# Tick placement of the softplus logarithm in the software-pipelined Mamba and Hadamard-FFN block

A Trainium2 kernel in Tile, reviewed for correctness before it was run.

## The reference

~~~python
import numpy as np
import jax
import jax.numpy as jnp
def _softmax(x, axis=-1):
    return jax.nn.softmax(x, axis=axis)
def _gelu(x):
    return jax.nn.gelu(x, approximate=True)
def _silu(x):
    return jax.nn.silu(x)
def _sigmoid(x):
    return jax.nn.sigmoid(x)
def _layernorm(x, axis=-1, eps=1e-05):
    m = jnp.mean(x, axis=axis, keepdims=True)
    v = jnp.var(x, axis=axis, keepdims=True)
    return (x - m) / jnp.sqrt(v + eps)
def _scatter_add(tgt, idx, src, axis=0):
    return tgt.at[idx].add(src)
def _segment_sum(src, seg, n):
    return jax.ops.segment_sum(src, seg, n)
kernel_name = 'mk_seq_preln_d1_jaxref_r8_28c167'
def setup_inputs(seed: int=0):
    np.random.seed(seed)
    _w = jnp.asarray
    def _L0_attn_setup():
        import jax, jax.numpy as jnp
        import numpy as np
        D_MODEL = 256
        D_INNER = 256
        D_XB = 64
        D_STATE = 32
        DT_RANK = 128
        D_FF = 704
        BATCH = 2
        SEQ = 128
        EPS = 1e-05
        def _rmsnorm(x, w):
            var = jnp.mean(jnp.square(x), axis=-1, keepdims=True)
            return x * jax.lax.rsqrt(var + EPS) * w
        def _selective_scan(x, dt, A, B, C):
            b, l, g, p = x.shape
            n = A.shape[-1]
            def step(h, inp):
                x_t, dt_t, B_t, C_t = inp
                dA = jnp.exp(dt_t[..., None] * A)
                h = dA * h + (dt_t * x_t)[..., None] * B_t[:, :, None, :]
                y = jnp.einsum('bgpn,bgn->bgp', h, C_t)
                return (h, y)
            h0 = jnp.zeros((b, g, p, n), x.dtype)
            xs = tuple((jnp.moveaxis(a, 1, 0) for a in (x, dt, B, C)))
            _, ys = jax.lax.scan(step, h0, xs)
            return jnp.moveaxis(ys, 0, 1)
        def _mamba(u, in_proj_w, dt_proj_w, dt_proj_b, A_log, D_param, out_proj_w):
            b, l, _ = u.shape
            zxbcdt = u @ in_proj_w.T
            splits = np.cumsum([D_INNER, D_XB, D_XB, D_INNER]).tolist()
            z, x, Bc, Cc, dt_raw = jnp.split(zxbcdt, splits, axis=-1)
            dt = jax.nn.softplus(dt_raw @ dt_proj_w.T + dt_proj_b)
            g = D_INNER // D_STATE
            g_kv = D_XB // D_STATE
            rep = g // g_kv
            x = jnp.repeat(x.reshape(b, l, g_kv, D_STATE), rep, axis=2)
            Bm = jnp.repeat(Bc.reshape(b, l, g_kv, D_STATE), rep, axis=2)
            Cm = Cc.reshape(b, l, g, D_STATE)
            A = -jnp.exp(A_log).reshape(g, D_STATE, D_STATE)
            dt = dt.reshape(b, l, g, D_STATE)
            y = _selective_scan(x, dt, A, Bm, Cm).reshape(b, l, D_INNER)
            y = y + x.reshape(b, l, D_INNER) * D_param
            y = y * jax.nn.silu(z)
            return y @ out_proj_w.T
        def _forward(hidden_states, in_proj_w, dt_proj_w, dt_proj_b, A_log, D_param, out_proj_w, gate_w, up_w, down_w, norm1_w, norm2_w):
            h = hidden_states + _mamba(_rmsnorm(hidden_states, norm1_w), in_proj_w, dt_proj_w, dt_proj_b, A_log, D_param, out_proj_w)
            xn = _rmsnorm(h, norm2_w)
            mlp = jax.nn.silu(xn @ gate_w.T) * (xn @ up_w.T) @ down_w.T
            return h + mlp
        key = jax.random.key(seed)
        ks = jax.random.split(key, 8)
        s = lambda k, shape, scale=0.02: jax.random.normal(k, shape, jnp.float32) * scale
        proj_dim = 2 * D_INNER + 2 * D_XB + DT_RANK
        return {'hidden_states': jax.random.normal(ks[0], (BATCH, SEQ, D_MODEL), jnp.float32), 'in_proj_w': s(ks[1], (proj_dim, D_MODEL)), 'dt_proj_w': s(ks[2], (D_INNER, DT_RANK)), 'dt_proj_b': jnp.full((D_INNER,), -4.6, jnp.float32), 'A_log': jnp.log(jnp.tile(jnp.arange(1, D_STATE + 1, dtype=jnp.float32), (D_INNER, 1))), 'D_param': jnp.ones((D_INNER,), jnp.float32), 'out_proj_w': s(ks[3], (D_MODEL, D_INNER)), 'gate_w': s(ks[4], (D_FF, D_MODEL)), 'up_w': s(ks[5], (D_FF, D_MODEL)), 'down_w': s(ks[6], (D_MODEL, D_FF)), 'norm1_w': jnp.ones((D_MODEL,), jnp.float32), 'norm2_w': jnp.ones((D_MODEL,), jnp.float32)}
    _L0_attn_in = _L0_attn_setup()
    def _L0_ffn_setup():
        import jax, jax.numpy as jnp
        import numpy as np
        B, S, D, H = (4, 256, 256, 1024)
        def fwht(x):
            orig_shape = x.shape
            n = orig_shape[-1]
            x = x.reshape(-1, n)
            h = 1
            while h < n:
                xb = x.reshape(-1, n // (2 * h), 2, h)
                a = xb[:, :, 0, :]
                b = xb[:, :, 1, :]
                x = jnp.stack([a + b, a - b], axis=2).reshape(-1, n)
                h *= 2
            scale = jnp.asarray(1.0 / np.sqrt(n), dtype=x.dtype)
            return (x * scale).reshape(orig_shape)
        key = jax.random.key(seed)
        kx, k1, k2, k3 = jax.random.split(key, 4)
        x = jax.random.normal(kx, (B, S, D), dtype=jnp.float32)
        W1 = jax.random.normal(k1, (H, D), dtype=jnp.float32) * (1.0 / np.sqrt(D))
        W2 = jax.random.normal(k2, (D, H), dtype=jnp.float32) * (1.0 / np.sqrt(H))
        W3 = jax.random.normal(k3, (H, D), dtype=jnp.float32) * (1.0 / np.sqrt(D))
        return {'x': x, 'W1': W1, 'W2': W2, 'W3': W3}
    _L0_ffn_in = _L0_ffn_setup()
    _d = {'L0_attn_hidden_states': _L0_attn_in['hidden_states'], 'L0_attn_in_proj_w': _L0_attn_in['in_proj_w'], 'L0_attn_dt_proj_w': _L0_attn_in['dt_proj_w'], 'L0_attn_dt_proj_b': _L0_attn_in['dt_proj_b'], 'L0_attn_A_log': _L0_attn_in['A_log'], 'L0_attn_D_param': _L0_attn_in['D_param'], 'L0_attn_out_proj_w': _L0_attn_in['out_proj_w'], 'L0_attn_gate_w': _L0_attn_in['gate_w'], 'L0_attn_up_w': _L0_attn_in['up_w'], 'L0_attn_down_w': _L0_attn_in['down_w'], 'L0_attn_norm1_w': _L0_attn_in['norm1_w'], 'L0_attn_norm2_w': _L0_attn_in['norm2_w'], 'L0_ffn_W1': _L0_ffn_in['W1'], 'L0_ffn_W2': _L0_ffn_in['W2'], 'L0_ffn_W3': _L0_ffn_in['W3']}
    _x0 = _d['L0_attn_hidden_states']
    _d['L0_attn_hidden_states'] = jax.random.normal(jax.random.fold_in(jax.random.key(seed), 1), (4, 1024, 256), dtype=_x0.dtype)
    del _x0
    return _d
def reference(L0_attn_hidden_states, L0_attn_in_proj_w, L0_attn_dt_proj_w, L0_attn_dt_proj_b, L0_attn_A_log, L0_attn_D_param, L0_attn_out_proj_w, L0_attn_gate_w, L0_attn_up_w, L0_attn_down_w, L0_attn_norm1_w, L0_attn_norm2_w, L0_ffn_W1, L0_ffn_W2, L0_ffn_W3):
    def _L0_attn_ref(hidden_states, in_proj_w, dt_proj_w, dt_proj_b, A_log, D_param, out_proj_w, gate_w, up_w, down_w, norm1_w, norm2_w):
        import jax, jax.numpy as jnp
        import numpy as np
        D_MODEL = 256
        D_INNER = 256
        D_XB = 64
        D_STATE = 32
        DT_RANK = 128
        D_FF = 704
        BATCH = 2
        SEQ = 128
        EPS = 1e-05
        def _rmsnorm(x, w):
            var = jnp.mean(jnp.square(x), axis=-1, keepdims=True)
            return x * jax.lax.rsqrt(var + EPS) * w
        def _selective_scan(x, dt, A, B, C):
            b, l, g, p = x.shape
            n = A.shape[-1]
            def step(h, inp):
                x_t, dt_t, B_t, C_t = inp
                dA = jnp.exp(dt_t[..., None] * A)
                h = dA * h + (dt_t * x_t)[..., None] * B_t[:, :, None, :]
                y = jnp.einsum('bgpn,bgn->bgp', h, C_t)
                return (h, y)
            h0 = jnp.zeros((b, g, p, n), x.dtype)
            xs = tuple((jnp.moveaxis(a, 1, 0) for a in (x, dt, B, C)))
            _, ys = jax.lax.scan(step, h0, xs)
            return jnp.moveaxis(ys, 0, 1)
        def _mamba(u, in_proj_w, dt_proj_w, dt_proj_b, A_log, D_param, out_proj_w):
            b, l, _ = u.shape
            zxbcdt = u @ in_proj_w.T
            splits = np.cumsum([D_INNER, D_XB, D_XB, D_INNER]).tolist()
            z, x, Bc, Cc, dt_raw = jnp.split(zxbcdt, splits, axis=-1)
            dt = jax.nn.softplus(dt_raw @ dt_proj_w.T + dt_proj_b)
            g = D_INNER // D_STATE
            g_kv = D_XB // D_STATE
            rep = g // g_kv
            x = jnp.repeat(x.reshape(b, l, g_kv, D_STATE), rep, axis=2)
            Bm = jnp.repeat(Bc.reshape(b, l, g_kv, D_STATE), rep, axis=2)
            Cm = Cc.reshape(b, l, g, D_STATE)
            A = -jnp.exp(A_log).reshape(g, D_STATE, D_STATE)
            dt = dt.reshape(b, l, g, D_STATE)
            y = _selective_scan(x, dt, A, Bm, Cm).reshape(b, l, D_INNER)
            y = y + x.reshape(b, l, D_INNER) * D_param
            y = y * jax.nn.silu(z)
            return y @ out_proj_w.T
        def _forward(hidden_states, in_proj_w, dt_proj_w, dt_proj_b, A_log, D_param, out_proj_w, gate_w, up_w, down_w, norm1_w, norm2_w):
            h = hidden_states + _mamba(_rmsnorm(hidden_states, norm1_w), in_proj_w, dt_proj_w, dt_proj_b, A_log, D_param, out_proj_w)
            xn = _rmsnorm(h, norm2_w)
            mlp = jax.nn.silu(xn @ gate_w.T) * (xn @ up_w.T) @ down_w.T
            return h + mlp
        return _forward(hidden_states, in_proj_w, dt_proj_w, dt_proj_b, A_log, D_param, out_proj_w, gate_w, up_w, down_w, norm1_w, norm2_w)
    def _L0_ffn_ref(x, W1, W2, W3):
        import jax, jax.numpy as jnp
        import numpy as np
        B, S, D, H = (4, 256, 256, 1024)
        def fwht(x):
            orig_shape = x.shape
            n = orig_shape[-1]
            x = x.reshape(-1, n)
            h = 1
            while h < n:
                xb = x.reshape(-1, n // (2 * h), 2, h)
                a = xb[:, :, 0, :]
                b = xb[:, :, 1, :]
                x = jnp.stack([a + b, a - b], axis=2).reshape(-1, n)
                h *= 2
            scale = jnp.asarray(1.0 / np.sqrt(n), dtype=x.dtype)
            return (x * scale).reshape(orig_shape)
        up_gate = jnp.einsum('bsd,hd->bsh', x, W1)
        up_lin = jnp.einsum('bsd,hd->bsh', x, W3)
        hidden = jax.nn.silu(up_gate) * up_lin
        hidden = fwht(hidden)
        out = jnp.einsum('bsh,dh->bsd', hidden, W2)
        return out
    x = L0_attn_hidden_states
    x = x + _L0_attn_ref(_layernorm(x, axis=-1), L0_attn_in_proj_w, L0_attn_dt_proj_w, L0_attn_dt_proj_b, L0_attn_A_log, L0_attn_D_param, L0_attn_out_proj_w, L0_attn_gate_w, L0_attn_up_w, L0_attn_down_w, L0_attn_norm1_w, L0_attn_norm2_w)
    x = x + _L0_ffn_ref(_layernorm(x, axis=-1), L0_ffn_W1, L0_ffn_W2, L0_ffn_W3)
    return x
_drawn_inputs = setup_inputs
def setup_inputs(seed=0):
    import zlib
    import numpy as np
    out = dict(_drawn_inputs(seed))
    spreads = {'L0_attn_dt_proj_b': (-4.599999904632568, 0.6),
     'L0_attn_D_param': (1.0, 0.6),
     'L0_attn_norm1_w': (1.0, 0.6),
     'L0_attn_norm2_w': (1.0, 0.6)}
    factors = {'L0_attn_in_proj_w': 5.19,
     'L0_attn_dt_proj_w': 8.0,
     'L0_attn_A_log': 8.0,
     'L0_attn_out_proj_w': 4.884,
     'L0_attn_gate_w': 21.813,
     'L0_attn_up_w': 19.537,
     'L0_attn_down_w': 19.649,
     'L0_ffn_W1': 8.0,
     'L0_ffn_W2': 8.0,
     'L0_ffn_W3': 8.0}
    for name, (base, spread) in spreads.items():
        noise = np.random.default_rng([zlib.crc32(name.encode()), seed]).standard_normal(out[name].shape)
        drawn = base * np.exp(spread * noise) if base else spread * noise
        out[name] = jnp.asarray(drawn.astype(out[name].dtype))
    for name, factor in factors.items():
        out[name] = (out[name] * factor).astype(out[name].dtype)
    return out
~~~

## The kernel before

This version produced NaN or inf:

~~~text
NonfiniteError: dt.float32@da_792_set:[[2048, 128], [1, 512]]_acted has 12740 nonfinite elements, 19.439697265625%
~~~

~~~python
from collections import defaultdict
from contextlib import ExitStack
from functools import partial
import concourse.bass as bass
import concourse.tile as tile
from concourse import mybir
from concourse._compat import with_exitstack
F32 = mybir.dt.float32
AF = mybir.ActivationFunctionType
ALU = mybir.AluOpType
PSUM = bass.MemoryType.PSUM
DRAM = bass.MemoryType.DRAM
P = 128
BATCH, SEQ, DM = 4, 1024, 256
DFF = 704
HID = 1024
T = 512
TT = T // P
EPS = 1e-5
CZ, CXB, CC, CDT = 0, 256, 384, 640
@with_exitstack
def tile_block(ctx: ExitStack, tc: tile.TileContext, a, out):
    nc = tc.nc
    wp = ctx.enter_context(tc.tile_pool(name="w", bufs=1))
    p1 = ctx.enter_context(tc.tile_pool(name="p1", bufs=1))
    p2 = ctx.enter_context(tc.tile_pool(name="p2", bufs=2))
    p3 = ctx.enter_context(tc.tile_pool(name="p3", bufs=3))
    pda = ctx.enter_context(tc.tile_pool(name="pda", bufs=4))
    sm = ctx.enter_context(tc.tile_pool(name="sm", bufs=4))
    dr = ctx.enter_context(tc.tile_pool(name="dr", bufs=2, space=DRAM))
    ps_b = ctx.enter_context(tc.tile_pool(name="ps_b", bufs=1, space=PSUM))
    ps_x = ctx.enter_context(tc.tile_pool(name="ps_x", bufs=1, space=PSUM))
    ps_y = ctx.enter_context(tc.tile_pool(name="ps_y", bufs=1, space=PSUM))
    ps_m = ctx.enter_context(tc.tile_pool(name="ps_m", bufs=4, space=PSUM))
    ctx.enter_context(tc.manual_schedule())
    def dense_psum():
        return ps_m.tile([P, T], F32, tag="dense", name="dense")
    def load(name, shape, src, dtype=F32):
        t = wp.tile(shape, dtype, tag=name, name=name)
        nc.sync.dma_start(out=t, in_=src)
        return t
    def load_x(u):
        u["x"] = p3.tile([P, TT, DM], F32, tag="x", name="x")
        b, c = u["b"], u["c"]
        nc.sync.dma_start(
            out=u["x"], in_=a["x"][b, c * T : (c + 1) * T, :].rearrange("(t p) d -> p t d", p=P)
        )
    us = [{"b": b, "c": c} for b in range(BATCH) for c in range(SEQ // T)]
    load_x(us[0])
    ident = load("ident", [P, P], a["ident"])
    n1 = load("n1", [P, 2], a["n1"])
    win = load("win", [P, 2, 768], a["win"].rearrange("(k p) f -> p k f", p=P))
    dtw = load("dtw", [P, DM], a["dtw"])
    dtb = load("dtb", [P, 2], a["dtb"])
    nega = load("nega", [P, 64], a["alog"])
    n2 = load("n2", [P, 2], a["n2"])
    dpar = load("dpar", [P, 2], a["dpar"])
    rsel = load("rsel", [P, 8, 32], a["rsel"])
    mhalf = wp.tile([P, TT], F32, tag="mhalf", name="mhalf")
    nc.vector.memset(mhalf, -0.5)
    w2h = wp.tile([P, 8, DM], F32, tag="w2h", name="w2h")
    W = {}
    def load_weights():
        W["wo"] = load("wo", [P, 2, DM], a["wo"].rearrange("(k p) f -> p k f", p=P))
        W["wg"] = load("wg", [P, 2, DFF], a["wg"].rearrange("(k p) f -> p k f", p=P))
        W["wu"] = load("wu", [P, 2, DFF], a["wu"].rearrange("(k p) f -> p k f", p=P))
        wd = W["wd"] = wp.tile([P, 6, DM], F32, tag="wd", name="wd")
        nc.sync.dma_start(
            out=wd[:, 0:5, :], in_=a["wd"][0:640, :].rearrange("(k p) f -> p k f", p=P)
        )
        nc.sync.dma_start(out=wd[0:64, 5, :], in_=a["wd"][640:DFF, :])
        W["had"] = load("had", [P, P], a["had"])
        big = W["big"] = p1.tile([P, 8, T], F32, tag="big", name="w2big")
        nc.sync.dma_start(out=big[:, :, 0:DM], in_=a["w2"].rearrange("(k p) f -> p k f", p=P))
    def load_weights2():
        W["w1"] = load("w1", [P, 2, HID], a["w1"].rearrange("(k p) f -> p k f", p=P))
        W["w3"] = load("w3", [P, 2, HID], a["w3"].rearrange("(k p) f -> p k f", p=P))
    load_x(us[1])
    def scale_win():
        for k in range(2):
            nc.vector.tensor_scalar(win[:, k, :], win[:, k, :], n1[:, k : k + 1], None, ALU.mult)
    def scale_weights():
        wo, wg, wu, wd = (W[n] for n in ("wo", "wg", "wu", "wd"))
        nc.vector.tensor_scalar(wo, wo, 0.5, None, ALU.mult)
        for k in range(2):
            nc.vector.tensor_scalar(wg[:, k, :], wg[:, k, :], n2[:, k : k + 1], None, ALU.mult)
            nc.vector.tensor_scalar(wu[:, k, :], wu[:, k, :], n2[:, k : k + 1], None, ALU.mult)
        nc.vector.tensor_scalar(wd[:, 0:5, :], wd[:, 0:5, :], 0.5, None, ALU.mult)
        nc.vector.tensor_scalar(wd[0:64, 5, :], wd[0:64, 5, :], 0.5, None, ALU.mult)
    def hadamard(step):
        big = W["big"]
        src, dst = big[:, :, 0:DM], big[:, :, DM:T]
        if step % 2:
            src, dst = dst, src
        h = 1 << step
        for lo in range(8):
            if lo & h:
                continue
            nc.gpsimd.tensor_tensor(dst[:, lo, :], src[:, lo, :], src[:, lo + h, :], ALU.add)
            nc.gpsimd.tensor_tensor(dst[:, lo + h, :], src[:, lo, :], src[:, lo + h, :], ALU.subtract)
    def hadamard_end(k):
        pw = dense_psum().rearrange("p (k d) -> p k d", k=2)
        for j in range(2):
            nc.tensor.matmul(
                pw[:, j, :], lhsT=W["had"], rhs=W["big"][:, k + j, DM:T], start=True, stop=True
            )
        nc.scalar.mul(w2h[:, k : k + 2, :], pw, 1.0 / 64.0)
    def row_stats(u, src, ts, centred=True):
        if 0 in ts:
            u["mv"] = sm.tile([P, 2, TT], F32, tag="mv", name="mv")
        for t in ts:
            junk = p1.tile([P, DM], F32, tag="junk", name="junk")
            nm, ms = u["mv"][:, 0, t : t + 1], u["mv"][:, 1, t : t + 1]
            if centred:
                nc.scalar.activation(
                    junk, src[:, t, :], AF.Identity, scale=-1.0 / (16 * DM), accum_out=nm
                )
            nc.scalar.activation(
                junk,
                src[:, t, :],
                AF.Square,
                bias=nm if centred else 0.0,
                scale=1.0 / 16,
                accum_out=ms,
            )
    def rsqrt_eps(dst, var):
        nc.gpsimd.tensor_scalar(dst, var, EPS, 1.0, ALU.add, ALU.mult)
        nc.gpsimd.tensor_tensor(dst, dst, mhalf, ALU.pow)
    def scaled_rows(dst, src, scale, bias, ts):
        for t in ts:
            nc.scalar.activation(
                dst[:, t, :],
                src[:, t, :],
                AF.Identity,
                bias=bias[:, t : t + 1] if bias is not None else 0.0,
                scale=scale[:, t : t + 1],
            )
    def transposes(u, src):
        u["pt"] = [dense_psum() for _ in range(2)]
        for k in range(2):
            for t in range(TT):
                nc.tensor.transpose(
                    u["pt"][k][:, t * P : (t + 1) * P], src[:, t, k * P : (k + 1) * P], ident
                )
    def transposed(u, name):
        u[name] = p3.tile([P, 2, T], F32, tag="T", name=name)
        for k in range(2):
            nc.scalar.copy(u[name][:, k, :], u["pt"][k])
    def project(w, col, n, src):
        dst = dense_psum()
        for k in range(2):
            nc.tensor.matmul(
                dst[:n],
                lhsT=w[:, k, col : col + n],
                rhs=src[:, k, :],
                start=(k == 0),
                stop=(k == 1),
            )
        return dst
    todo = defaultdict(lambda: defaultdict(list))
    def at(tick, lane, fn, *args):
        todo[tick][lane].append(partial(fn, *args))
    def run(tick, lane):
        for fn in todo[tick].pop(lane, ()):
            fn()
    def gated(tick, u, dst, wa, wb, col, n, src):
        g = {}
        def pe():
            g["pg"] = project(W[wa], col, n, u[src])
            g["pu"] = project(W[wb], col, n, u[src])
        def act():
            g["th"] = p2.tile([P, T], F32, tag="th", name="th")
            g["up"] = p2.tile([P, T], F32, tag="up", name="up")
            nc.scalar.activation(g["th"][:n], g["pg"][:n], AF.Tanh, scale=0.5)
            nc.scalar.copy(g["up"][:n], g["pu"][:n])
        def dve():
            nc.vector.scalar_tensor_tensor(
                g["th"][:n], g["th"][:n], 1.0, g["pg"][:n], ALU.add, ALU.mult
            )
        def pool():
            nc.gpsimd.tensor_tensor(u[dst[0]][:n, dst[1], :], g["th"][:n], g["up"][:n], ALU.mult)
        at(tick, "PE", pe)
        at(tick + 1, "ACT", act)
        at(tick + 1, "DVE", dve)
        at(tick + 1 + tick % 2, "POOL", pool)
    def add_rows(tick, u, lhs, rhs, per_tick, lane="PE"):
        po = {}
        def pe(t):
            if t % 2 == 0:
                po[t // 2] = dense_psum().rearrange("p (t d) -> p t d", t=2)
            left, right = lhs(), rhs()
            n = len(left)
            for k in range(n):
                nc.tensor.matmul(
                    po[t // 2][:, t % 2, :],
                    lhsT=left[k][:, t * P : (t + 1) * P],
                    rhs=right[k],
                    start=(k == 0),
                    stop=(k == n - 1),
                )
        def add(i):
            hr = u["hr"][:, 2 * i : 2 * i + 2, :]
            nc.vector.tensor_tensor(hr, hr, po[i], ALU.add)
        for t in range(TT):
            at(tick + t // per_tick, lane, pe, t)
            if t % 2:
                at(tick + t // per_tick + 1, "DVE", add, t // 2)
    def pre(u, H):
        s = {}
        def small():
            s["small"] = t = sm.tile([P, 5, TT], F32, tag="s", name="s")
            r1, q, var = t[:, 0, :], t[:, 2, :], u["mv"][:, 1, :]
            rsqrt_eps(r1, var)
            nc.gpsimd.tensor_tensor(q, var, r1, ALU.mult)
            nc.gpsimd.tensor_tensor(q, q, r1, ALU.mult)
            rsqrt_eps(q, q)
        def small_end():
            r1, nm1, q, rr, nmr = (s["small"][:, i, :] for i in range(5))
            nm16 = u["mv"][:, 0, :]
            nc.gpsimd.tensor_tensor(rr, r1, q, ALU.mult)
            nc.gpsimd.tensor_tensor(nmr, nm16, rr, ALU.mult)
            nc.gpsimd.tensor_scalar(nmr, nmr, 16.0, None, ALU.mult)
            nc.gpsimd.tensor_tensor(nm1, nm16, r1, ALU.mult)
            nc.gpsimd.tensor_scalar(nm1, nm1, 16.0, None, ALU.mult)
            u["r1"], u["nm1"], s["rr"], s["nmr"] = r1, nm1, rr, nmr
        def un(ts):
            if 0 in ts:
                s["un"] = p1.tile([P, TT, DM], F32, tag="tok", name="un")
            scaled_rows(s["un"], u["x"], s["rr"], s["nmr"], ts)
        def pe_x():
            s["px"] = project(win, CXB, P, u["ut"])
            s["pr"] = project(win, CDT, P, u["ut"])
        def act_x():
            s["xb"] = p2.tile([P, T], F32, tag="tmp", name="xb")
            nc.scalar.copy(s["xb"], s["px"])
            s["raw"] = p2.tile([P, T], F32, tag="tmp", name="raw")
            nc.scalar.copy(s["raw"], s["pr"])
        def dma_xb():
            u["xbd"] = dr.tile([P, T], F32, tag="xbd", name="xbd")
            nc.sync.dma_start(out=u["xbd"], in_=s["xb"])
        def dma_xr(kv):
            if kv == 0:
                u["xr"] = p2.tile([P, 2, T], F32, tag="xr", name="xr")
            for b in range(4):
                rows = u["xbd"][32 * kv + 8 * b : 32 * kv + 8 * b + 8, :]
                nc.sync.dma_start(
                    out=u["xr"][32 * b : 32 * b + 32, kv, :],
                    in_=rows.unsqueeze(0).broadcast_to([4, 8, T]),
                )
        def pe_dt():
            s["pv"] = [dense_psum() for _ in range(2)]
            for h in range(2):
                nc.tensor.matmul(
                    s["pv"][h], lhsT=dtw[:, h * P : (h + 1) * P], rhs=s["raw"], start=True, stop=True
                )
        def act_v(hs):
            if 0 in hs:
                for n in ("e", "vp", "dt"):
                    s[n] = [p2.tile([P, T], F32, tag=n, name=n) for _ in range(2)]
                u["dtd"] = dr.tile([2, 32, 4, T], F32, tag="dtd", name="dtd")
                u["ud"] = dr.tile([2, 32, 4, T], F32, tag="ud", name="ud")
            for h in hs:
                bias = dtb[:, h : h + 1]
                nc.scalar.activation(s["e"][h], s["pv"][h], AF.Abs, bias=bias)
                nc.scalar.activation(s["vp"][h], s["pv"][h], AF.Relu, bias=bias)
        def act_e(hs):
            for h in hs:
                nc.scalar.activation(s["e"][h], s["e"][h], AF.Exp, scale=-1.0)
        def act_ln(hs):
            for h in hs:
                nc.scalar.activation(s["dt"][h], s["e"][h], AF.Ln, bias=1.0)
        def dve_w(h):
            s["w1m"] = p1.tile([P, T], F32, tag="w1m", name="w1m")
            nc.vector.tensor_scalar(s["w1m"], s["e"][h], 1.0, -1.0, ALU.add, ALU.add)
        def minus_w(h, eng):
            eng.tensor_tensor(s["e"][h], s["e"][h], s["w1m"], ALU.subtract)
        def plus_e(h, eng):
            eng.tensor_tensor(s["dt"][h], s["dt"][h], s["e"][h], ALU.add)
        def make_dt(h, eng):
            dt = s["dt"][h]
            eng.tensor_tensor(dt, dt, s["vp"][h], ALU.add)
        def dma_dt(h):
            nc.sync.dma_start(out=u["dtd"][h].rearrange("m b t -> b m t"), in_=s["dt"][h])
        def make_u(h, eng):
            eng.tensor_tensor(s["e"][h], s["dt"][h], u["xr"][:, h, :], ALU.mult)
        def dma_u(h):
            nc.sync.dma_start(out=u["ud"][h].rearrange("m b t -> b m t"), in_=s["e"][h])
        def pe_c(h):
            s["pc"] = project(win, CC + h * P, P, u["ut"])
        def act_c(h):
            if h == 0:
                u["cd"] = dr.tile([2, P, T], F32, tag="cd", name="cd")
            s["cc"] = p2.tile([P, T], F32, tag="tmp", name="cc")
            nc.scalar.copy(s["cc"], s["pc"])
        def dma_c(h):
            nc.sync.dma_start(out=u["cd"][h], in_=s["cc"])
        def pe_z(h):
            s["pz"] = project(win, CZ + h * P, P, u["ut"])
        def act_z(h):
            if h == 0:
                u["zs"] = p2.tile([P, 2, T], F32, tag="zs", name="zs")
            nc.scalar.activation(u["zs"][:, h, :], s["pz"], AF.Tanh, scale=0.5)
        def dve_z(h):
            zs = u["zs"][:, h, :]
            nc.vector.scalar_tensor_tensor(zs, zs, 1.0, s["pz"], ALU.add, ALU.mult)
        if H == 0:
            at(-45, "ACT", row_stats, u, u["x"], range(TT))
            at(-39, "POOL", small)
            at(-37, "POOL", small_end)
            at(-32, "ACT", un, range(TT))
            at(-30, "PE", lambda: transposes(u, s["un"]))
            at(-30, "ACTend", transposed, u, "ut")
            at(-24, "PE", pe_x)
            at(-23, "ACT", act_x)
            at(-23, "SP", dma_xb)
            at(-22, "SP", dma_xr, 0)
            at(-16, "PE", pe_dt)
            at(-16, "PE", pe_c, 0)
            at(-15, "PE", pe_z, 0)
            at(-15, "ACT", act_v, (0,))
            at(-15, "ACT", act_e, (0,))
            at(-15, "ACT", act_ln, (0,))
            at(-14, "DVE", dve_w, 0)
            for fn in (minus_w, plus_e, make_dt, make_u):
                at(-13, "DVE", fn, 0, nc.vector)
            at(-13, "SP", dma_dt, 0)
            at(-13, "SP", dma_u, 0)
            at(-12, "ACT", act_c, 0)
            at(-12, "ACT", act_v, (1,))
            at(-12, "ACT", act_z, 0)
            at(-11, "DVE", dve_z, 0)
            at(-3, "SP", dma_c, 0)
            at(0, "ACT", act_e, (1,))
            at(0, "ACT", act_ln, (1,))
            at(0, "SP", dma_xr, 1)
        else:
            if H > 32:
                at(H - 54, "SP", load_x, u)
            at(H - 45, "ACTend", lambda: row_stats(u, u["x"], (0, 1)))
            at(H - 43, "ACTend", lambda: row_stats(u, u["x"], (2, 3)))
            at(H - 39, "POOL", small)
            at(H - 37, "POOL", small_end)
            at(H - 32, "ACT", un, (0, 1))
            at(H - 31, "ACT", un, (2, 3))
            at(H - 30, "PE", lambda: transposes(u, s["un"]))
            at(H - 30, "ACTend", transposed, u, "ut")
            at(H - 24, "PE", pe_x)
            at(H - 23, "ACT", act_x)
            at(H - 22, "SP", dma_xb)
            at(H - 20, "SP", dma_xr, 0)
            at(H - 19, "SP", dma_xr, 1)
            at(H - 16, "PE", pe_dt)
            at(H - 16, "PE", pe_c, 0)
            at(H - 15, "PE", pe_z, 0)
            at(H - 15, "ACT", act_v, (0, 1))
            at(H - 14, "ACT", act_c, 0)
            at(H - 14, "ACT", act_e, (0, 1))
            at(H - 14, "ACT", act_z, 0)
            at(H - 13, "ACTend", act_ln, (0, 1))
            at(H - 13, "DVE", dve_w, 0)
            at(H - 13, "DVE", dve_z, 0)
            at(H - 13, "POOL", minus_w, 0, nc.gpsimd)
            at(H - 12, "SP", dma_c, 0)
            at(H - 11, "POOL", plus_e, 0, nc.gpsimd)
            at(H - 11, "POOL", make_dt, 0, nc.gpsimd)
            at(H - 9, "SP", dma_dt, 0)
            at(H - 9, "POOL", make_u, 0, nc.gpsimd)
            at(H - 7, "SP", dma_u, 0)
        at(H - 10, "PE", pe_c, 1)
        at(H - 9, "ACT", act_c, 1)
        at(H - 9, "PE", pe_z, 1)
        at(H - 8, "ACT", act_z, 1)
        at(H - 8, "DVE", dve_z, 1)
        at(H - 1, "SPend", dma_c, 1)
        at(H + 4, "DVE", dve_w, 1)
        at(H + 5, "POOL", minus_w, 1, nc.gpsimd)
        at(H + 5, "POOL", plus_e, 1, nc.gpsimd)
        at(H + 5, "POOL", make_dt, 1, nc.gpsimd)
        at(H + 7, "SP", dma_dt, 1)
        at(H + 7, "POOL", make_u, 1, nc.gpsimd)
        at(H + 9, "SP", dma_u, 1)
    def post(u, E):
        s = {}
        def hr(ts):
            if 0 in ts:
                u["hr"] = p2.tile([P, TT, DM], F32, tag="hr", name="hr")
            scaled_rows(u["hr"], u["x"], u["r1"], u["nm1"], ts)
        def small2():
            t = sm.tile([P, 2, TT], F32, tag="s2", name="s2")
            r3 = t[:, 1, :]
            rsqrt_eps(r3, u["mv"][:, 1, :])
            s["r3"] = r3
        def small3():
            t = sm.tile([P, 2, TT], F32, tag="s2", name="s2")
            nm, r4 = t[:, 0, :], t[:, 1, :]
            nm16, var = u["mv"][:, 0, :], u["mv"][:, 1, :]
            rsqrt_eps(r4, var)
            nc.gpsimd.tensor_tensor(nm, nm16, r4, ALU.mult)
            nc.gpsimd.tensor_scalar(nm, nm, 16.0, None, ALU.mult)
            s["r4"], s["nm"] = r4, nm
        def hn(scale, bias):
            s["tok"] = p1.tile([P, TT, DM], F32, tag="tok", name="hn")
            scaled_rows(s["tok"], u["hr"], s[scale], s[bias] if bias else None, range(TT))
        def big(name):
            u[name] = p1.tile([P, 8, T], F32, tag="big", name=name)
        def store():
            b, c = u["b"], u["c"]
            nc.sync.dma_start(
                out=out[b, c * T : (c + 1) * T, :].rearrange("(t p) d -> p t d", p=P), in_=u["hr"]
            )
        at(E + 3, "ACT", hr, (0, 1))
        at(E + 4, "ACT", hr, (2, 3))
        add_rows(
            E + 3,
            u,
            lambda: [u["yt"][:, k, :] for k in range(2)],
            lambda: [W["wo"][:, k, :] for k in range(2)],
            4,
            "PEend",
        )
        at(E + 5, "ACTend", lambda: row_stats(u, u["hr"], (0, 1), False))
        at(E + 6, "ACTend", lambda: row_stats(u, u["hr"], (2, 3), False))
        at(E + 7, "POOL", small2)
        at(E + 8, "ACT", hn, "r3", None)
        at(E + 9, "PE", lambda: transposes(u, s["tok"]))
        at(E + 9, "ACTend", transposed, u, "ht")
        at(E + 9, "POOL", lambda: nc.gpsimd.tensor_tensor(u["hr"], u["hr"], u["x"], ALU.add))
        at(E + 10, "PE", big, "m")
        sizes = [min(P, DFF - c * P) for c in range(6)]
        for c, n in enumerate(sizes):
            gated(E + 10 + c, u, ("m", c), "wg", "wu", c * P, n, "ht")
        add_rows(
            E + 18,
            u,
            lambda: [u["m"][:n, c, :] for c, n in enumerate(sizes)],
            lambda: [W["wd"][:n, c, :] for c, n in enumerate(sizes)],
            1,
        )
        at(E + 20, "ACTend", lambda: row_stats(u, u["hr"], (0, 1)))
        at(E + 22, "ACTend", lambda: row_stats(u, u["hr"], (2, 3)))
        at(E + 23, "POOL", small3)
        at(E + 24, "ACT", hn, "r4", "nm")
        at(E + 25, "PE", lambda: transposes(u, s["tok"]))
        at(E + 25, "ACTend", transposed, u, "xt")
        at(E + 26, "PE", big, "g")
        for c in range(8):
            gated(E + 26 + c, u, ("g", c), "w1", "w3", c * P, P, "xt")
        add_rows(
            E + 36,
            u,
            lambda: [u["g"][:, c, :] for c in range(8)],
            lambda: [w2h[:, c, :] for c in range(8)],
            1,
        )
        at(E + 41, "SP", store)
    an = nega.rearrange("p (h j b a) -> p h j b a", h=2, j=4, b=4)
    NQ = 16 * len(us)
    qs = [
        {"u": us[q // 16], "h": q // 8 % 2, "j": q // 2 % 4, "g": q % 2, "n": q % 16}
        for q in range(NQ)
    ]
    def spread(s, dst, src):
        m = 8 * s["j"] + 4 * s["g"]
        rows = s["u"][src][s["h"], m : m + 4].rearrange("q b t -> q (b t)")
        nc.sync.dma_start(
            out=dst.rearrange("p b t -> p (b t)"),
            in_=rows.unsqueeze(0).broadcast_to([32, 4, 4 * T]),
        )
    def dma_da(q):
        s = qs[q]
        s["da"] = pda.tile([P, 4, T], F32, tag="da", name="da")
        spread(s, s["da"], "dtd")
    def dma_ub(q):
        s = qs[q]
        s["ub"] = p2.tile([P, 4, T], F32, tag="ub", name="ub")
        spread(s, s["ub"], "ud")
        if s["n"] % 8 == 0:
            u, h = s["u"], s["h"]
            u["br"] = p2.tile([P, T], F32, tag="br", name="br")
            nc.sync.dma_start(
                out=u["br"],
                in_=u["xbd"][64 + 32 * h : 96 + 32 * h, :].unsqueeze(1).broadcast_to([32, 4, T]),
            )
    def dma_cr(q):
        s = qs[q]
        if s["g"]:
            s["cr"] = qs[q - 1]["cr"]
            return
        s["cr"] = p2.tile([P, T], F32, tag="cr", name="cr")
        src = s["u"]["cd"][s["h"], 32 * s["j"] : 32 * s["j"] + 32, :]
        nc.sync.dma_start(out=s["cr"], in_=src.unsqueeze(1).broadcast_to([32, 4, T]))
    def exp(q, b):
        s = qs[q]
        da = s["da"][:, b, :]
        nc.scalar.activation(
            da, da, AF.Exp, scale=an[:, s["h"], s["j"], b, s["g"] : s["g"] + 1]
        )
    def carry_of(s):
        return s["u"]["carry"][:, s["h"], s["j"], :, s["g"]]
    def times_b(q, b0):
        s = qs[q]
        u = s["u"]
        first = s["n"] % 8 == 0 and b0 == 0
        if first:
            u["pb"] = ps_b.tile([P, T], F32, tag="b", name="pb")
            nc.scalar.copy(u["pb"], u["br"])
        s["bx"] = ps_x.tile([P, 2, T], F32, tag="bx", name="bx")
        by = u["br"] if first else u["pb"]
        nc.vector.tensor_tensor(
            s["bx"], s["ub"][:, b0 : b0 + 2, :], by.unsqueeze(1).broadcast_to([P, 2, T]), ALU.mult
        )
    def scan(q, b):
        s = qs[q]
        u = s["u"]
        da = s["da"][:, b, :]
        start = 0.0 if u["c"] == 0 else carry_of(s)[:, b : b + 1]
        nc.vector.tensor_tensor_scan(da, da, s["bx"][:, b % 2, :], start, ALU.mult, ALU.add)
    def times_c(q):
        s = qs[q]
        u = s["u"]
        if u["c"] == 0:
            if s["n"] == 0:
                kept = p2.tile([P, 2, 4, 4, 2], F32, tag="carry", name="carry")
                u["carry"] = us[us.index(u) + 1]["carry"] = kept
            nc.gpsimd.tensor_copy(carry_of(s), s["da"][:, :, T - 1])
        nc.gpsimd.tensor_tensor(
            s["da"], s["da"], s["cr"].unsqueeze(1).broadcast_to([P, 4, T]), ALU.mult
        )
    def sum_states(q):
        s = qs[q]
        u = s["u"]
        first, last = s["n"] % 8 == 0, s["n"] % 8 == 7
        if first:
            u["py"] = ps_y.tile([P, T], F32, tag="y", name="py")
        for b in range(4):
            nc.tensor.matmul(
                u["py"][32 * b : 32 * b + 32, :],
                lhsT=rsel[:, 2 * s["j"] + s["g"], :],
                rhs=s["da"][:, b, :],
                start=first,
                stop=last,
            )
        if last:
            at(2 * q + 4, "DVE", y_dx, u, s["h"])
            at(2 * q + 5, "POOL0", y_z, u, s["h"])
    def y_dx(u, h):
        if h == 0:
            u["yt"] = p3.tile([P, 2, T], F32, tag="T", name="yt")
        nc.vector.scalar_tensor_tensor(
            u["yt"][:, h, :], u["xr"][:, h, :], dpar[:, h : h + 1], u["py"], ALU.mult, ALU.add
        )
    def y_z(u, h):
        nc.gpsimd.tensor_tensor(u["yt"][:, h, :], u["yt"][:, h, :], u["zs"][:, h, :], ALU.mult)
    for k, u in enumerate(us):
        pre(u, 32 * k)
        post(u, 32 * k + 32)
    def weights_ready():
        nc.scalar.activation(nega, nega, AF.Exp)
        nc.vector.tensor_scalar(nega, nega, -1.0, None, ALU.mult)
    at(-31, "ACT", weights_ready)
    at(-34, "DVE", scale_win)
    at(1, "SPend", load_weights)
    at(15, "SPend", load_weights2)
    at(16, "DVE", scale_weights)
    for i in range(3):
        at(11 + 2 * i, "POOL", hadamard, i)
    for i in range(4):
        at(18 + i, "PE", hadamard_end, 2 * i)
    def has(q):
        return 0 <= q < NQ
    tick = min(todo)
    while todo:
        q, half = divmod(tick, 2)
        run(tick, "PE")
        run(tick, "ACT")
        if has(q + 1):
            for b in (2 * half, 2 * half + 1):
                exp(q + 1, b)
        if has(q):
            times_b(q, 2 * half)
            scan(q, 2 * half)
        run(tick, "DVE")
        if has(q):
            scan(q, 2 * half + 1)
        run(tick, "POOL0")
        if half == 0 and has(q - 1):
            times_c(q - 1)
        run(tick, "POOL")
        if half == 1 and has(q - 1):
            sum_states(q - 1)
        run(tick, "PEend")
        run(tick, "ACTend")
        run(tick, "SP")
        if half == 1:
            if has(q + 2):
                dma_ub(q + 2)
            if has(q + 3):
                dma_da(q + 3)
            if has(q + 2):
                dma_cr(q + 2)
        run(tick, "SPend")
        assert not todo[tick], (tick, list(todo[tick]))
        del todo[tick]
        tick += 1
def _laid_out(i):
    import numpy as np
    b, j, r = np.meshgrid(np.arange(4), np.arange(4), np.arange(8), indexing="ij")
    half = (32 * j + 8 * b + r).reshape(-1)
    order = np.concatenate([half, P + half])
    def cols(v):
        return v.reshape(2, P).T
    rsel = np.zeros((32, 4, 8, 32), np.float32)
    for m in range(8):
        for q in range(4):
            rsel[:, q, m, 4 * m + q] = 1.0
    had = np.ones((1, 1), np.float32)
    while had.shape[0] < P:
        had = np.block([[had, had], [had, -had]])
    w = {k.split("_", 2)[2]: v for k, v in i.items()}
    win = w["in_proj_w"].T
    laid = {
        "x": w["hidden_states"],
        "win": np.concatenate([win[:, order], win[:, 256:]], axis=1),
        "dtw": w["dt_proj_w"].T[:, order],
        "dtb": cols(w["dt_proj_b"][order]),
        "alog": w["A_log"].reshape(64, 4, 32).transpose(2, 1, 0).reshape(P, 64),
        "dpar": cols(w["D_param"][order]),
        "wo": w["out_proj_w"].T[order],
        "wg": w["gate_w"].T,
        "wu": w["up_w"].T,
        "wd": w["down_w"].T,
        "n1": cols(w["norm1_w"]),
        "n2": cols(w["norm2_w"]),
        "w1": w["W1"].T,
        "w2": w["W2"].T,
        "w3": w["W3"].T,
        "ident": np.eye(P, dtype=np.float32),
        "rsel": rsel.reshape(P, 8, 32),
        "had": had.astype(np.float32),
    }
    return {k: np.ascontiguousarray(v) for k, v in laid.items()}
def kernel(**inputs):
    import concourse.bacc as bacc
    import numpy as np
    from concourse.bass_utils import run_bass_kernel_spmd
    laid = _laid_out({k: np.asarray(v) for k, v in inputs.items()})
    nc = bacc.Bacc("TRN2", target_bir_lowering=False, num_devices=1)
    aps = {
        k: nc.dram_tensor(f"in_{k}", v.shape, mybir.dt.from_np(v.dtype), kind="ExternalInput").ap()
        for k, v in laid.items()
    }
    out = nc.dram_tensor("out_0", (BATCH, SEQ, DM), F32, kind="ExternalOutput").ap()
    with tile.TileContext(nc) as tc:
        tile_block(tc, aps, out)
    r = run_bass_kernel_spmd(nc, [{f"in_{k}": v for k, v in laid.items()}], core_ids=[0])
    return r.results[0]["out_0"]
~~~

## The change

The kernel runs a pre-normed Mamba block, its gated MLP and a Hadamard-rotated FFN over eight 512-token chunks, with a hand-written table of ticks and lanes that overlaps one chunk's scan with its neighbours' projections. Softplus is built as `relu(v) + ln(1+e) + (e - ((1+e)-1))` with `e = exp(-|v|)`, so that tiny step sizes stay exact under the very large decay rates. The change issues the logarithm of every chunk after the first in the `ACT` lane of tick H-13. It then reads `e` before the Vector and Pool steps of that tick turn `e` into the rounding residue.

~~~diff
--- before.py
+++ after.py
@@ -355,9 +355,9 @@
             at(H - 15, "ACT", act_v, (0, 1))
             at(H - 14, "ACT", act_c, 0)
             at(H - 14, "ACT", act_e, (0, 1))
             at(H - 14, "ACT", act_z, 0)
-            at(H - 13, "ACTend", act_ln, (0, 1))
+            at(H - 13, "ACT", act_ln, (0, 1))
             at(H - 13, "DVE", dve_w, 0)
             at(H - 13, "DVE", dve_z, 0)
             at(H - 13, "POOL", minus_w, 0, nc.gpsimd)
             at(H - 12, "SP", dma_c, 0)
~~~

## The check

The check is the build for the chip, then a run in the instruction-level simulator with its race detector on. The run must end, and the outputs must be finite and agree with the reference within bounds. The ways it can end:

A. it passes
B. a data race: two accesses to the same memory (SBUF, PSUM or DRAM) that nothing orders, a PSUM bank conflict among them
C. a semaphore race: a wait that different increments can meet, or an increment or clear that is not ordered with a wait and can change what the wait sees
D. deadlock or hang: instructions wait on each other for ever, whether the build finds the cycle, the simulator stops, or the run times out
E. NaN or inf turns up in an output or on the way
F. wrong values: finite, but they differ from the reference by more than the check allows
G. a read of memory that was never written or still holds another tile's data, or an access out of bounds
H. the build refuses the kernel: no space, an operand or instruction that the hardware rules do not allow, or a check of the builder such as low-precision accumulation
I. the chip stops the program with an error

## The review, before the run

**The changed line.** Within a tick the order is PE, ACT, DVE, POOL0, POOL, PEend, ACTend, SP, SPend.
- Before, `act_ln` in `ACTend` ran after `minus_w(0)` in POOL, so it took `ln(1 + residue)`. The step size became about the size of the residue plus relu, often slightly negative.
- Decay rates reach 32^8, about 1e12, so `exp` overflowed. The `[[2048, 128], [1, 512]]` pattern in the report is one `da[:, b, :]`.
- Now the order is `act_e` at H-14, `act_ln` at H-13 ACT, `dve_w(0)` at H-13 DVE, `minus_w(0)` at H-13 POOL. `plus_e` and `make_dt` follow at H-11.
- Half 1 gets `dve_w` at H+4 and `minus_w` at H+5, also after the logarithm.
- The sum is non-negative. When 1+e rounds to 1 it equals e. At e = 6.5e-8 it is 1.19e-7 - 5.4e-8.

The move allocates no tile, and every new dependency points backwards in program order.

**Slots, checked with H = 32k.**
- `x`, 3 slots: loaded at H-54, last read at H+41, reused at H+42. Safe.
- `T`, 3 slots: ut H-30..H-9, yt H+18..H+35, ht H+41..H+47, xt H+57..H+65. At most three are live. Safe.
- `e`, `vp`, `dt`: last used by H+9, rewritten from H+17. Safe.
- `w1m`, one slot: read at H-13, rewritten at H+4, read at H+5. Safe.
- `big`: g is read until H+71; the next m starts at H+74. Safe.
- `zs` and `xr` live 49 and 54 ticks of the 64 that two slots give. Safe.

**PSUM.** The `py` sums use four 32-partition slices of one bank. The Trainium skill's PSUM page makes accumulation bits clear per bank and quadrant, so the four `start=first` groups do not disturb each other.

**Layouts.** The channel order 32b+8j+r agrees across `order`, `dtd`, `xr`, `rsel`, `alog` and `wo`. The 0.5 factors for tanh-based silu and the 1/64 Hadamard scale are right.

**Late-bound names in the prologue: least trust.** `act_c(h)` stores its tile under one key, `s["cc"] = p2.tile(...)`. `dma_c(h)` looks up `s["cc"]` when it runs.
- For H > 0: `act_c(0)` H-14, `dma_c(0)` H-12, `act_c(1)` H-9, `dma_c(1)` H-1. Each store sees its own tile.
- For H == 0: `at(-12, "ACT", act_c, 0)`, then the shared `at(H - 9, "ACT", act_c, 1)` at -9, and only then `at(-3, "SP", dma_c, 0)`. By tick -3, `s["cc"]` is the half-1 tile.

`cd[0]` therefore receives C of groups 4 to 7, and `dma_c(1)` at -1 writes the same data to `cd[1]`. The half-0 tile is written and never read. Tile sees a legal, initialised, ordered read, so neither a race nor a NaN is reported.

`dma_cr(0)` at tick -3 and the later `dma_cr` calls for q = 2, 4 and 6 then load the wrong C for q = 0 to 7. In batch 0, tokens 0 to 511, half of the inner channels are contracted with another group's C.

**Size of the error.** x, B and C are around 2.4, and the step size is often above 1. The scan term is roughly dt·x·ΣBC, in the tens to hundreds, while `x*D` is only a few. The wrong half dominates `y` for one eighth of all tokens, far beyond rounding. `carry` does not involve C, so later chunks are unaffected.

The old failure was consistent with chunk 1, the first chunk on the `else` branch. Chunk 0 would have run finite with this defect unseen, and the change does not touch it.

Chances: A 7%, B 2%, C 1%, D 2%, E 5%, F 80%, G 2%, H 1%, I 0%.

Forecast: F

## The result

The version gave wrong values.

~~~text
output 0 (4, 1024, 256): relative error 3.754e-01 (under 2e-2 is asked for); farthest at (0, 109, 119): -2984.02587890625 for 3884.69091796875
~~~

## The repair

A later version passed the same check. Against the failing version:

~~~diff
--- before.py
+++ after.py
@@ -290,10 +290,10 @@
         def act_c(h):
             if h == 0:
                 u["cd"] = dr.tile([2, P, T], F32, tag="cd", name="cd")
-            s["cc"] = p2.tile([P, T], F32, tag="tmp", name="cc")
-            nc.scalar.copy(s["cc"], s["pc"])
+            s["cc", h] = p2.tile([P, T], F32, tag="tmp", name="cc")
+            nc.scalar.copy(s["cc", h], s["pc"])
         def dma_c(h):
-            nc.sync.dma_start(out=u["cd"][h], in_=s["cc"])
+            nc.sync.dma_start(out=u["cd"][h], in_=s["cc", h])
         def pe_z(h):
             s["pz"] = project(win, CZ + h * P, P, u["ut"])
         def act_z(h):
~~~

## Why

**The fault.** It lies in a pair of closures in `pre`. `act_c(h)` stores each half's C tile under one dictionary key, and `dma_c(h)` looks that key up only when it runs:

- `s["cc"] = p2.tile([P, T], F32, tag="tmp", name="cc")`
- `nc.sync.dma_start(out=u["cd"][h], in_=s["cc"])`

This is right only if `dma_c(0)` runs before `act_c(1)`.

**Order of events.** For the chunks with H > 0 the calls run at H-14 `act_c(0)`, H-12 `dma_c(0)`, H-9 `act_c(1)` and H-1 `dma_c(1)`. Each store finds its own tile.

The `H == 0` branch postpones the first store with `at(-3, "SP", dma_c, 0)`. The lines shared by both branches still place `at(H - 9, "ACT", act_c, 1)` at tick -9. The order for chunk 0 is therefore -12 `act_c(0)`, -9 `act_c(1)`, -3 `dma_c(0)`, -1 `dma_c(1)`. At tick -3 `s["cc"]` already names the half-1 tile.

Both `cd[0]` and `cd[1]` receive columns `CC + 128` onward, which are C for groups 4 to 7. The half-0 tile is written and never read.

**From there to the message.** `dma_cr(0)` also runs at tick -3, after the `SP` lane. It and the `dma_cr` calls for q = 2, 4 and 6 read `cd[0]`, and the odd q up to 7 reuse those tiles. `times_c` then multiplies the states of the first half of the channels by another group's C, in batch 0, tokens 0 to 511.

Every read is of written memory, in an order that Tile enforces, so no race or uninitialised read is reported. The output is finite and wrong.

The farthest element, (0, 109, 119), lies in that chunk. If the printed relative error is a ratio of norms, its square is 0.141, a little more than the one eighth of tokens affected. An error about as large as the signal in those tokens alone would give that. The message does not define the ratio, so this is consistency, not proof.

`carry_of(s)` is copied before the multiplication by `cr`, so the state handed to chunk 1 is not damaged.

**The move under review.** Before it, `act_ln` ran in `ACTend` of tick H-13, after `minus_w(0)` had overwritten `e` with the rounding residue. After it, the logarithm reads `e` first. The run no longer reported non-finite values, and the moved line is still in the version that passes. It is a correct change that uncovered an older defect. Chunk 0 uses the other branch, which the diff does not touch.

**The repair.** All of its changed lines belong to the cure. The allocation and the `nc.scalar.copy` use `s["cc", h]`, and so does the `in_=` of the store. `dma_c(0)` then names the half-0 tile whatever has run since.

The tag `tmp` has two slots in `p2`, so half 0 (live from -12 to -3) and half 1 (live from -9 to -1) each have one. The next `tmp` tile is chunk 1's `xb`, at tick 9. No slot count or tick had to change. The cause is removed, since the store now issues from the right tile. The failing and passing versions differ in these lines alone, so the two results decide it.

**Not settled.** The evidence does not show the error token by token. It also does not show which chunk the earlier non-finite report came from; that it was chunk 1 is inferred from the schedule.

## On a chip

A chip would store the same wrong C tile, because the mistaken tile is chosen in Python while the kernel is built and the DMA is issued with the wrong source. This rests on the code; no chip run is shown.

## The review in hindsight

The review named the cause and the letter. The deciding step was to list the ticks of `act_c` and `dma_c` separately for each branch of `pre`: "By tick -3, `s["cc"]` is the half-1 tile." It then followed the wrong tile to `dma_cr(0)` and to tokens 0 to 511 of batch 0, where the farthest element was found. It also explained why the earlier failure would have hidden this defect.

One point is loose, the size estimate. That "the step size is often above 1" was stated without working. `dtb` has a median of -4.6. The projected part has a spread of about 2.37 · 0.16 · sqrt(128), or 4.3. That puts roughly one step in eight above 1, so at a typical step the product dt·x·ΣBC is well below "the tens to hundreds", although the state with decay rate 1 also keeps what earlier large steps left in it. The few large steps dominate the mean square, so the forecast stands.

## What to carry to other kernels

When closures in a hand-placed schedule share a name such as `s["cc"]`, list every write and every read of that name in tick order, once for each branch that places them. A branch that postpones a consumer past the producer's next call makes the consumer take the newer tile, and in this run neither the build nor the race detector reported it. When a change cures a NaN, check the untouched paths as well, since the earlier failure may have stopped the run before their values were compared.
